# A change to a kernel

A Trainium2 kernel in Tile for eight cores. Each change is traced through the code before it is run; then its result is given, and at the end why.

## The inputs

From the reference program:

~~~python
kernel_name = 'mk_seq_postln_d1_jaxref_r8_99d7b2'
~~~

The reference program's inputs, by name, type and shape, before any split over the cores:

~~~text
L0_attn_x: bfloat16 [32, 256, 128]
L0_attn_qkv_w: bfloat16 [384, 128]
L0_attn_qkv_b: bfloat16 [384]
L0_attn_proj_w: bfloat16 [128, 128]
L0_attn_proj_b: bfloat16 [128]
L0_ffn_ln1_w: bfloat16 [128]
L0_ffn_c_attn_w: bfloat16 [128, 384]
L0_ffn_c_proj_w: bfloat16 [128, 128]
L0_ffn_ln2_w: bfloat16 [128]
L0_ffn_router_w: bfloat16 [128, 8]
L0_ffn_w1: bfloat16 [128, 2048]
L0_ffn_w2: bfloat16 [2048, 128]
~~~

## The kernel

This version passes the check below.

~~~python
import math
import numpy as np
import ml_dtypes
from concourse import mybir
import concourse.bass as bass
BF = mybir.dt.bfloat16
F16 = mybir.dt.float16
F32 = mybir.dt.float32
U32 = mybir.dt.uint32
ALU = mybir.AluOpType
ACTF = mybir.ActivationFunctionType
AX = mybir.AxisListType
NB = 4
SC = 1.0 / math.sqrt(8.0)
EPS = 1e-5
def input_shard_spec():
    return {"L0_attn_x": (("core_a", "core_b", "hbm"), None, None)}
def _consts():
    bf = ml_dtypes.bfloat16
    c = {}
    perm = np.zeros((128, 256), np.float32)
    perm[:, :128] = np.eye(128)
    for i in range(64):
        perm[2 * i + 1, 128 + 2 * i] = -1.0
        perm[2 * i, 128 + 2 * i + 1] = 1.0
    pos = np.arange(256, dtype=np.float64)
    inv = 1.0 / 10000.0 ** (np.arange(0, 8, 2) / 8.0)
    ang = pos[:, None] * inv[None, :]
    cos = np.repeat(np.cos(ang), 2, axis=1)
    sin = np.repeat(np.sin(ang), 2, axis=1)
    cs = np.stack([cos[:, ::1], sin[:, ::1]], 1).reshape(2, 128, 16).transpose(1, 0, 2).reshape(128, 32)
    r = np.arange(128)
    mk = np.zeros((128, 6), np.float32)
    for j in range(2):
        mk[:, j] = (r // 16) % 2 == j
    for j in range(4):
        mk[:, 2 + j] = (r // 8) % 4 == j
    hm = np.zeros((128, 8, 8), np.float32)
    for h in range(8):
        hm[h * 16 : h * 16 + 8, h, :] = 1.0
    iota = np.tile(np.arange(8, dtype=np.float32), (128, 1))
    c["cf"] = np.concatenate([cs, mk, hm.reshape(128, 64), iota], 1).astype(np.float32)
    tri = (r[None, :] >= r[:, None]).astype(np.float32)
    pool = np.zeros((128, 8), np.float32)
    pool[r, r % 8] = 1.0
    ones0 = np.zeros((128, 128), np.float32)
    ones0[0] = 1.0
    c["cb"] = np.concatenate([np.eye(128, dtype=np.float32), perm, ones0], 1).astype(bf)
    c["cb2"] = np.concatenate([np.tile(tri, (1, 4)), pool], 1).astype(bf)
    il = np.zeros((128, 2, 2, 128), np.float16)
    for t in range(2):
        for s in range(2):
            for p in range(128):
                q = 2 * p + s - 128 * t
                if 0 <= q < 128:
                    il[q, t, s, p] = 1.0
    c["ch"] = np.concatenate([np.eye(128, dtype=np.float16), il.reshape(128, 512)], 1)
    return c
def kernel(tc, ins, outs):
    nc = tc.nc
    out = outs[0]
    ins = {k: v[tuple(slice(None) for _ in v.shape)] for k, v in ins.items()}
    x = ins["L0_attn_x"]
    cst = {k: nc.inline_tensor(v, name="c_" + k) for k, v in _consts().items()}
    V, S, G, T, SY = nc.vector, nc.scalar, nc.gpsimd, nc.tensor, nc.sync
    with (
        tc.sbuf_pool(name="const", bufs=1) as cp,
        tc.sbuf_pool(name="pers", bufs=1) as pp,
        tc.sbuf_pool(name="work", bufs=3) as wp,
        tc.sbuf_pool(name="ptile", bufs=6) as ptp,
        tc.sbuf_pool(name="hpool", bufs=6) as hp,
        tc.psum_pool(name="psS", bufs=2) as psS,
        tc.psum_pool(name="psA", bufs=1) as psA,
        tc.psum_pool(name="psM", bufs=2) as psM,
        tc.psum_pool(name="psZ", bufs=1) as psZ,
    ):
        def load(name, ap, shape, dt, eng=SY):
            t = cp.tile(shape, dt, name=name)
            eng.dma_start(out=t[:], in_=ap)
            return t
        xs = pp.tile([128, 8, 128], BF, name="xs")
        xr = x.rearrange("b (t p) c -> p b t c", p=128)
        xsv = xs[:].rearrange("p (b t) c -> p b t c", t=2)
        SY.dma_start(out=xsv[:, 0], in_=xr[:, 0])
        cb = load("cb", cst["cb"][:, :], [128, 512], BF, S)
        qkvw = cp.tile([128, 3, 128], BF, name="qkvw")
        SY.dma_start(out=qkvw[:], in_=ins["L0_attn_qkv_w"].rearrange("(k p) c -> p k c", p=128))
        braw = cp.tile([1, 512], BF, name="braw")
        qkvb = ins["L0_attn_qkv_b"]
        S.dma_start(out=braw[:, 0:384], in_=qkvb.unsqueeze(0))
        cf = load("cf", cst["cf"][:, :], [128, 110], F32, S)
        ch = load("ch", cst["ch"][:, :], [128, 640], F16)
        cb2 = load("cb2", cst["cb2"][:, :], [128, 520], BF)
        SY.dma_start(out=xsv[:, 1:4], in_=xr[:, 1:4])
        ident, perm, ones0 = cb[:, 0:128], cb[:, 128:384], cb[:, 384:512]
        ident16, ilv = ch[:, 0:128], ch[:, 128:640].rearrange("p (t s q) -> p t s q", t=2, s=2)
        csv, mk, hm, iota8 = cf[:, 0:32].rearrange("p (t k d) -> p t k d", t=2, k=2), cf[:, 32:38], cf[:, 38:102], cf[:, 102:110]
        tri, pool8 = cb2[:, 0:512], cb2[:, 512:520]
        bvcol = cp.tile([128, 1], BF, name="bvcol")
        SY.dma_start(out=bvcol[:], in_=qkvb[256:384].unsqueeze(1))
        pw = cp.tile([128, 128], BF, name="pw")
        SY.dma_start(out=pw[:], in_=ins["L0_attn_proj_w"][:, :])
        pbraw = cp.tile([1, 128], BF, name="pbraw")
        SY.dma_start(out=pbraw[:], in_=ins["L0_attn_proj_b"].unsqueeze(0))
        lnw = cp.tile([128, 2], BF, name="lnw")
        SY.dma_start(out=lnw[:, 0:1], in_=ins["L0_ffn_ln1_w"].unsqueeze(1))
        SY.dma_start(out=lnw[:, 1:2], in_=ins["L0_ffn_ln2_w"].unsqueeze(1))
        caw = cp.tile([128, 384], BF, name="caw")
        SY.dma_start(out=caw[:], in_=ins["L0_ffn_c_attn_w"][:, :])
        cpw = cp.tile([128, 128], BF, name="cpw")
        SY.dma_start(out=cpw[:], in_=ins["L0_ffn_c_proj_w"][:, :])
        rtw = cp.tile([128, 8], BF, name="rtw")
        SY.dma_start(out=rtw[:], in_=ins["L0_ffn_router_w"][:, :])
        w1 = cp.tile([128, 2048], BF, name="w1")
        SY.dma_start(out=w1[:], in_=ins["L0_ffn_w1"][:, :])
        w2 = cp.tile([128, 16, 128], BF, name="w2")
        SY.dma_start(out=w2[:], in_=ins["L0_ffn_w2"].rearrange("(k p) c -> p k c", p=128))
        lnwf = cp.tile([128, 2], F32, name="lnwf")
        mhalf = cp.tile([128, 2], F32, name="mhalf")
        econ = cp.tile([128, 2], F32, name="econ")
        caws = cp.tile([128, 384], F16, name="caws")
        w1s = cp.tile([128, 2048], F16, name="w1s")
        rtws = cp.tile([128, 8], F16, name="rtws")
        sh1 = cp.tile([128, 1], F32, name="sh1")
        sh2 = cp.tile([128, 1], F32, name="sh2")
        brow = cp.tile([128, 512], BF, name="brow")
        va = []
        for i in range(8):
            t = pp.tile([128, 2, 16, 9], F16, name=f"va{i}")
            va.append(t)
        rl_all = pp.tile([128, 8, 32], F32, name="rl_all")
        xT = pp.tile([128, 8, 128], BF, name="xT")
        wcat = cp.tile([128, 512], BF, name="wcat")
        wv = cp.tile([128, 128], BF, name="wv")
        pwT = cp.tile([128, 128], F16, name="pwT")
        prow = cp.tile([128, 128], F16, name="prow")
        qka = [pp.tile([128, 2, 32, 16], F16, name=f"qka{i}") for i in range(2)]
        kwa = [pp.tile([128, 2, 16, 16], F16, name=f"kwa{i}") for i in range(2)]
        cna = [pp.tile([128, 2, 16, 16], F16, name=f"cna{i}") for i in range(2)]
        kq1 = [pp.tile([128, 2, 4, 256], F16, name=f"kq1{i}") for i in range(3)]
        kq2 = [pp.tile([128, 4, 256], F16, name=f"kq2{i}") for i in range(4)]
        qms = [pp.tile([128, 2, 2, 256], F16, name=f"qm{i}") for i in range(3)]
        qm2s = [pp.tile([128, 4, 256], F16, name=f"qm2{i}") for i in range(3)]
        x1s = [pp.tile([128, 2, 128], F16, name=f"x1{i}") for i in range(4)]
        xn1T = [pp.tile([128, 2, 128], F16, name=f"xn1T{i}") for i in range(4)]
        xn2T = [pp.tile([128, 2, 128], F16, name=f"xn2T{i}") for i in range(4)]
        z2s = [pp.tile([128, 2, 128], F16, name=f"z2{i}") for i in range(4)]
        gates = [pp.tile([128, 8, 2], F32, name=f"gt{i}") for i in range(4)]
        fins = [pp.tile([128, 2, 128], BF, name=f"fin{i}") for i in range(4)]
        everys = [pp.tile([128, 8, 256], BF, name=f"every{i}") for i in range(4)]
        avs, zps = {}, {}
        def qka_init(i, eng):
            eng.memset(qka[i][:], 0.0)
            eng.memset(qka[i][:, :, 16:32, 8:9], 1.0)
        def rstd(dst, var, n):
            e = wp.tile([128, n], F32, name="rse")
            G.tensor_scalar(out=e[:], in0=var, scalar1=EPS, scalar2=1.0, op0=ALU.add, op1=ALU.mult)
            G.tensor_tensor(out=dst, in0=e[:], in1=mhalf[:, 0:n], op=ALU.pow)
        def prep_late():
            G.memset(prow[:], 0.0)
            G.tensor_copy(out=lnwf[:], in_=lnw[:])
            pt = psM.tile([128, 128], BF, name="m")
            T.transpose(pt[:], pw[:], ident)
            V.tensor_copy(out=pwT[:], in_=pt[:])
            yield
            pt = psM.tile([1, 128], F32, name="m")
            T.matmul(pt[:], lhsT=bvcol[:], rhs=pwT[:], start=True, stop=True)
            V.tensor_tensor(out=prow[0:1, :], in0=pt[:], in1=pbraw[:], op=ALU.add)
            G.tensor_scalar(out=caws[:], in0=caw[:], scalar1=lnwf[:, 0:1], scalar2=1.0, op0=ALU.mult, op1=ALU.mult)
            yield
        def prep_moe():
            G.tensor_scalar(out=rtws[:], in0=rtw[:], scalar1=lnwf[:, 1:2], scalar2=1.0, op0=ALU.mult, op1=ALU.mult)
            for k in range(8):
                G.tensor_scalar(out=w1s[:, 256 * k : 256 * k + 256], in0=w1[:, 256 * k : 256 * k + 256],
                                scalar1=lnwf[:, 1:2], scalar2=1.0, op0=ALU.mult, op1=ALU.mult)
                yield
        def zero(eng, *aps):
            for ap in aps:
                eng.memset(ap, 0.0)
                yield
        def stageA1(b):
            qk, kw, cn, kq, vb = qka[b % 2], kwa[b % 2], cna[b % 2], kq1[b % 3], va[b]
            E = V if b == 0 else G
            copy = S.copy if b < 2 else V.tensor_copy
            pt = psM.tile([128, 2, 128], BF, name="m")
            for t in range(2):
                T.transpose(pt[:, t, :], xs[:, 2 * b + t, :], ident)
            V.tensor_copy(out=xT[:, 2 * b : 2 * b + 2, :], in_=pt[:])
            if b == 0:
                pt = psM.tile([128, 512], F32, name="m")
                for k in range(2):
                    T.matmul(pt[:, 256 * k : 256 * k + 256], lhsT=qkvw[:, k, :], rhs=perm, start=True, stop=True)
                for k in range(2):
                    (V.tensor_copy if k == 0 else S.copy)(
                        out=wcat[:].rearrange("p (s k c) -> p k s c", s=2, k=2)[:, k],
                        in_=pt[:].rearrange("p (k s c) -> p k s c", s=2, k=2)[:, k],
                    )
            yield
            for t in range(2):
                ps = psM.tile([128, 512], F32, name="m")
                T.matmul(ps[:], lhsT=xT[:, 2 * b + t, :], rhs=wcat[:], start=True, stop=False)
                T.matmul(ps[:], lhsT=ones0, rhs=brow[:], start=False, stop=True)
                t1 = wp.tile([128, 32, 8], F32, name="t1")
                t2 = wp.tile([128, 32, 8], F32, name="t2")
                for k, tk in enumerate((t1, t2)):
                    V.tensor_tensor(
                        out=tk[:], in0=ps[:, 256 * k : 256 * k + 256].rearrange("p (h d) -> p h d", d=8),
                        in1=csv[:, t, k, :].unsqueeze(1).to_broadcast([128, 32, 8]), op=ALU.mult)
                E.tensor_tensor(out=qk[:, t, :, 0:8], in0=t1[:], in1=t2[:], op=ALU.add)
                if b > 0:
                    yield
            if b == 0:
                pt = psZ.tile([128, 128], BF, name="z")
                T.transpose(pt[:], qkvw[:, 2, :], ident)
                S.copy(out=wv[:], in_=pt[:])
            kk = qk[:, :, 16:32, 0:8]
            sq = wp.tile([128, 2, 16, 8], F32, name="sq")
            E.tensor_tensor(out=sq[:], in0=kk, in1=kk, op=ALU.mult)
            if b > 0:
                yield
            if b > 1:
                yield
            ps = psM.tile([128, 4, 256], F16, name="m")
            for t in range(2):
                for k in range(4):
                    T.transpose(
                        ps[:, k, 128 * t : 128 * t + 128],
                        qk[:, t, 8 * k : 8 * k + 8, :].rearrange("p h e -> p (h e)"), ident16)
            qkT = wp.tile([128, 4, 256], F16, name="qkT")
            copy(out=qkT[:], in_=ps[:])
            n1 = wp.tile([128, 32], F32, name="n1")
            n2 = wp.tile([128, 32], F32, name="n2")
            n3 = wp.tile([128, 32], F32, name="n3")
            if b > 1:
                yield
            V.tensor_reduce(out=n1[:], in_=sq[:].rearrange("p t h d -> p (t h) d"), axis=AX.X, op=ALU.add)
            V.tensor_tensor(out=n2[:], in0=n1[:], in1=n1[:], op=ALU.mult)
            V.tensor_scalar(out=n3[:], in0=n2[:], scalar1=40000.0, scalar2=None, op0=ALU.add)
            V.reciprocal(out=n3[:], in_=n3[:])
            V.tensor_tensor(out=n2[:], in0=n2[:], in1=n3[:], op=ALU.mult)
            for t in range(2):
                E.tensor_tensor(
                    out=kw[:, t, :, 0:8], in0=qk[:, t, 16:32, 0:8],
                    in1=n2[:, 16 * t : 16 * t + 16].unsqueeze(2).to_broadcast([128, 16, 8]), op=ALU.mult)
            for g in range(4):
                (S.copy if b == 0 else V.tensor_copy)(
                    out=kq[32 * g : 32 * g + 32, :, g, :], in_=qkT[32 * g : 32 * g + 32, 2:4, :])
            yield
            if b > 0:
                yield
            ps = psM.tile([128, 2, 8], F32, name="m")
            for u in range(2):
                for t in range(2):
                    T.matmul(ps[:, u, :], lhsT=kw[:, t, 8 * u : 8 * u + 8, :].rearrange("p h e -> p (h e)"),
                             rhs=pool8, start=(t == 0), stop=(t == 1))
            kg = wp.tile([128, 2, 8, 8], F16, name="kg")
            for u in range(2):
                V.tensor_tensor(
                    out=kg[:, u, :, :], in0=ps[:, u, :].unsqueeze(1).to_broadcast([128, 8, 8]),
                    in1=hm.rearrange("p (h g) -> p h g", g=8), op=ALU.mult)
            if b > 0:
                yield
            ps = psM.tile([128, 2, 2, 64], F32, name="m")
            for t in range(2):
                for u in range(2):
                    T.matmul(ps[:, t, u, :], lhsT=qkT[:, u, 128 * t : 128 * t + 128],
                             rhs=kg[:, u, :, :].rearrange("p h g -> p (h g)"), start=True, stop=True)
            V.tensor_reduce(
                out=cn[:, :, :, 8], in_=ps[:].rearrange("p t u (h g) -> p t (u h) g", g=8),
                axis=AX.X, op=ALU.max, negate=True)
            if b > 0:
                yield
            ps = psM.tile([128, 2, 256], F16, name="m")
            for t in range(2):
                for u in range(2):
                    T.transpose(ps[:, u, 128 * t : 128 * t + 128],
                                cn[:, t, 8 * u : 8 * u + 8, :].rearrange("p h e -> p (h e)"), ident16)
            qc = wp.tile([128, 2, 256], F16, name="qc")
            V.tensor_tensor(out=qc[:], in0=ps[:], in1=qkT[:, 0:2, :], op=ALU.add)
            for j in range(2):
                V.tensor_scalar(out=qms[b % 3][:, :, j, :], in0=qc[:], scalar1=mk[:, j : j + 1], scalar2=None, op0=ALU.mult)
            ps = psM.tile([128, 2, 128], F32, name="m")
            for t in range(2):
                T.matmul(ps[:, t, :], lhsT=xT[:, 2 * b + t, :], rhs=wv[:], start=True, stop=True)
            copy(out=vb[:, :, :, 0:8], in_=ps[:].rearrange("p t (h d) -> p t h d", d=8))
            yield
        def newav(b):
            avs[b] = psA.tile([128, 2, 16, 9], F32, name="av")
        def iterB1(b, i):
            u, g = i // 4, i % 4
            s = psS.tile([128, 2, 512], F32, name="s")
            for kb in range(2):
                T.matmul(s[:, kb, :], lhsT=kq1[b % 3][:, u, g, 128 * kb : 128 * kb + 128],
                         rhs=qms[b % 3][:, u, :, :].rearrange("p j q -> p (j q)"), start=True, stop=True)
            p = ptp.tile([128, 2, 2, 256], BF, name="p")
            S.activation(out=p[:].rearrange("p k j q -> p (k j q)"), in_=s[:].rearrange("p k q -> p (k q)"),
                         func=ACTF.Exp, bias=sh1[:, 0:1], scale=SC)
            def later():
                if i == 0:
                    newav(b)
                av = avs[b]
                for j in range(2):
                    h = 8 * u + 2 * g + j
                    for qb in range(2):
                        for kb in range(2):
                            T.matmul(av[:, qb, h, :], lhsT=p[:, kb, j, 128 * qb : 128 * qb + 128],
                                     rhs=va[b][:, kb, h, :], start=(kb == 0), stop=(kb == 1))
            return later
        def iterB2(b, i):
            g, jp = i // 2, i % 2
            vv, kq = va[4 + b], kq2[b]
            s = psS.tile([128, 1024], F32, name="s")
            q2 = qm2s[b % 3][:, 2 * jp : 2 * jp + 2, :]
            T.matmul(s[:, 0:512].rearrange("p (t j q) -> p t j q", t=2, j=2), lhsT=kq[:, g, 0:128],
                     rhs=q2.rearrange("p j (t q) -> p t j q", t=2), start=True, stop=True)
            T.matmul(s[:, 512:768].rearrange("p (j q) -> p j q", j=2), lhsT=kq[:, g, 128:256],
                     rhs=q2[:, :, 128:256], start=True, stop=True)
            p = ptp.tile([128, 3, 2, 128], BF, name="p")
            S.activation(out=p[:].rearrange("p a j q -> p (a j q)"), in_=s[:, 0:768], func=ACTF.Exp, bias=sh2[:, 0:1], scale=SC)
            if jp == 0:
                V.tensor_tensor(
                    out=p[:, 0:3:2, :, :].rearrange("p a j q -> p a (j q)"),
                    in0=p[:, 0:3:2, :, :].rearrange("p a j q -> p a (j q)"),
                    in1=tri.rearrange("p (a f) -> p a f", a=2), op=ALU.mult)
            else:
                for a in (0, 2):
                    G.affine_select(
                        out=p[:, a, :, :], in_=p[:, a, :, :], pattern=[[0, 2], [1, 128]],
                        compare_op=ALU.is_ge, fill=0.0, base=0, channel_multiplier=-1)
            def later():
                if i == 0:
                    newav(4 + b)
                av = avs[4 + b]
                for j in range(2):
                    h = 4 * g + 2 * jp + j
                    T.matmul(av[:, 0, h, :], lhsT=p[:, 0, j, :], rhs=vv[:, 0, h, :], start=True, stop=True)
                    T.matmul(av[:, 1, h, :], lhsT=p[:, 1, j, :], rhs=vv[:, 0, h, :], start=True, stop=False)
                    T.matmul(av[:, 1, h, :], lhsT=p[:, 2, j, :], rhs=vv[:, 1, h, :], start=False, stop=True)
            return later
        def iterD(b, q):
            xf = xn2T[b][:].rearrange("p t q -> p (t q)")
            s = psS.tile([128, 4, 256], F32, name="s")
            for f in range(4):
                T.matmul(s[:, f, :], lhsT=w1s[:, 128 * (4 * q + f) : 128 * (4 * q + f) + 128], rhs=xf, start=True, stop=True)
            h = hp.tile([128, 4, 256], F16, name="h")
            S.activation(out=h[:].rearrange("p f q -> p (f q)"), in_=s[:].rearrange("p f q -> p (f q)"), func=ACTF.Gelu)
            pr = hp.tile([128, 2, 2, 128], F16, name="pr")
            def later():
                ps = psM.tile([128, 2, 2, 128], F32, name="m")
                for e in range(2):
                    for t in range(2):
                        for f in range(2):
                            T.matmul(ps[:, e, t, :], lhsT=h[:, 2 * e + f, t:256:2],
                                     rhs=w2[:, 4 * q + 2 * e + f, :], start=(f == 0), stop=(f == 1))
                V.tensor_tensor(out=pr[:], in0=ps[:],
                                in1=gates[b][:, 2 * q : 2 * q + 2, :].unsqueeze(3).to_broadcast([128, 2, 2, 128]), op=ALU.mult)
                V.tensor_tensor(out=pr[:, 0], in0=pr[:, 0], in1=pr[:, 1], op=ALU.add)
            def last():
                if q == 0:
                    z = psZ.tile([128, 2, 128], F32, name="z") if b % 2 == 1 else psA.tile([128, 2, 128], F32, name="av")
                    zps[b] = z
                    for s2 in range(2):
                        for t in range(2):
                            T.matmul(z[:, s2, :], lhsT=ilv[:, t, s2, :], rhs=z2s[b][:, t, :], start=(t == 0 and s2 == 0), stop=False)
                z = zps[b]
                T.matmul(z[:].rearrange("p t c -> p (t c)"), lhsT=ident16, rhs=pr[:, 0].rearrange("p t c -> p (t c)"),
                         start=False, stop=(q == 3))
            return later, last
        def attn_norm(av, slot, yT):
            rl = rl_all[:, slot, :].rearrange("p (t h) -> p t h", t=2)
            V.reciprocal(out=rl, in_=av[:, :, :, 8])
            y = wp.tile([128, 2, 128], F16, name="y")
            V.tensor_tensor(
                out=y[:].rearrange("p t (h d) -> p (t h) d", d=8),
                in0=av[:].rearrange("p t h d -> p (t h) d")[:, :, 0:8],
                in1=rl_all[:, slot, :].unsqueeze(2).to_broadcast([128, 32, 8]), op=ALU.mult)
            yield
            ps = psM.tile([128, 2, 128], F16, name="m")
            for t in range(2):
                T.transpose(ps[:, t, :], y[:, t, :], ident16)
            V.tensor_copy(out=yT[:], in_=ps[:])
            yield
        def stats(src):
            st = wp.tile([128, 2, 6], F32, name="st")
            mv = wp.tile([128, 2, 2], F32, name="mv")
            for t in range(2):
                V.bn_stats(out=st[:, t, :], in_=src[:, t, :])
            for t in range(2):
                V.bn_aggr(out=mv[:, t, :], in_=st[:, t, :])
            r = wp.tile([128, 2], F32, name="r")
            rstd(r[:], mv[:, :, 1], 2)
            return mv, r
        def norm(dst, src, mv, r):
            for t in range(2):
                V.tensor_scalar(out=dst[:, t, :], in0=src[:, t, :], scalar1=mv[:, t, 0:1], scalar2=r[:, t : t + 1],
                                op0=ALU.subtract, op1=ALU.mult)
        def stageC1(b):
            yT = wp.tile([128, 2, 128], F16, name="yT")
            yield from attn_norm(avs[b], 2 * b, yT)
            z = psZ.tile([128, 2, 128], F32, name="z")
            for t in range(2):
                T.matmul(z[:, t, :], lhsT=yT[:, t, :], rhs=pwT[:], start=True, stop=False)
                T.matmul(z[:, t, :], lhsT=ident, rhs=xs[:, 2 * b + t, :], start=False, stop=False)
                T.matmul(z[:, t, :], lhsT=ones0, rhs=prow[:], start=False, stop=True)
            mv, r = stats(z)
            v2 = wp.tile([128, 2], F32, name="v2")
            G.tensor_tensor(out=v2[:], in0=r[:], in1=r[:], op=ALU.mult)
            G.tensor_tensor(out=v2[:], in0=v2[:], in1=mv[:, :, 1], op=ALU.mult)
            r2 = wp.tile([128, 2], F32, name="r2")
            rstd(r2[:], v2[:], 2)
            yield
            yield
            yield
            x1 = x1s[b]
            norm(x1, z, mv, r)
            xn = wp.tile([128, 2, 128], F16, name="xn")
            yield
            yield
            yield
            for t in range(2):
                V.tensor_scalar(out=xn[:, t, :], in0=x1[:, t, :], scalar1=r2[:, t : t + 1], scalar2=None, op0=ALU.mult)
            yield
            ps = psM.tile([128, 2, 128], F16, name="m")
            for t in range(2):
                T.transpose(ps[:, t, :], xn[:, t, :], ident16)
            xt = xn1T[b]
            V.tensor_copy(out=xt[:], in_=ps[:])
            yield
            xf = xt[:].rearrange("p t q -> p (t q)")
            ps = psM.tile([128, 2, 256], F32, name="m")
            for k in range(2):
                T.matmul(ps[:, k, :], lhsT=caws[:, 128 * k : 128 * k + 128], rhs=xf, start=True, stop=True)
            qk2 = wp.tile([128, 2, 256], F16, name="qk2")
            V.tensor_copy(out=qk2[:], in_=ps[:])
            for g in range(4):
                V.tensor_copy(out=kq2[b][32 * g : 32 * g + 32, g, :], in_=qk2[32 * g : 32 * g + 32, 1, :])
            for j in range(4):
                V.tensor_scalar(out=qm2s[b % 3][:, j, :], in0=qk2[:, 0, :], scalar1=mk[:, 2 + j : 3 + j], scalar2=None, op0=ALU.mult)
            yield
            ps = psM.tile([128, 2, 128], F32, name="m")
            for t in range(2):
                T.matmul(ps[:, t, :], lhsT=xt[:, t, :], rhs=caws[:, 256:384], start=True, stop=True)
            V.tensor_copy(out=va[4 + b][:, :, :, 0:8], in_=ps[:].rearrange("p t (h d) -> p t h d", d=8))
            yield
        def stageC2(b):
            yT = wp.tile([128, 2, 128], F16, name="yT")
            yield from attn_norm(avs[4 + b], 2 * b + 1, yT)
            z = psZ.tile([128, 2, 128], F32, name="z")
            for t in range(2):
                T.matmul(z[:, t, :], lhsT=yT[:, t, :], rhs=cpw[:], start=True, stop=False)
                T.matmul(z[:, t, :], lhsT=ident16, rhs=x1s[b][:, t, :], start=False, stop=True)
            mv, r = stats(z)
            V.tensor_tensor(out=z2s[b][:], in0=z[:], in1=x1s[b][:], op=ALU.add)
            yield
            yield
            yield
            xn = wp.tile([128, 2, 128], F16, name="xn")
            norm(xn, z, mv, r)
            yield
            ps = psM.tile([128, 2, 128], F16, name="m")
            for t in range(2):
                T.transpose(ps[:, t, :], xn[:, t, :], ident16)
            xt = xn2T[b]
            V.tensor_copy(out=xt[:], in_=ps[:])
            yield
            ps = psM.tile([128, 2, 8], F32, name="m")
            for t in range(2):
                T.matmul(ps[:, t, :], lhsT=xt[:].rearrange("p t q -> p (t q)")[:, t:256:2], rhs=rtws[:], start=True, stop=True)
            lg = wp.tile([128, 2, 8], F32, name="lg")
            V.tensor_copy(out=lg[:], in_=ps[:])
            mx = wp.tile([128, 2, 8], F32, name="mx")
            ix = wp.tile([128, 2, 8], U32, name="ix")
            for t in range(2):
                V.max(out=mx[:, t, :], in_=lg[:, t, :])
            d = wp.tile([128, 2], F32, name="gd")
            V.tensor_tensor(out=d[:], in0=mx[:, :, 1], in1=mx[:, :, 0], op=ALU.subtract)
            e2 = wp.tile([128, 2], F32, name="ge")
            G.tensor_tensor(out=e2[:], in0=econ[:], in1=d[:], op=ALU.pow)
            for t in range(2):
                V.max_index(out=ix[:, t, :], in_max=mx[:, t, :], in_values=lg[:, t, :])
            ixf = wp.tile([128, 2, 2], F32, name="ixf")
            V.tensor_copy(out=ixf[:], in_=ix[:, :, 0:2])
            yield
            if b < 3:
                yield
            g = wp.tile([128, 2, 2], F32, name="gg")
            g1 = wp.tile([128, 2], F32, name="g1")
            V.tensor_scalar(out=g1[:], in0=e2[:], scalar1=1.0, scalar2=None, op0=ALU.add)
            V.reciprocal(out=g[:, :, 0], in_=g1[:])
            V.tensor_tensor(out=g[:, :, 1], in0=e2[:], in1=g[:, :, 0], op=ALU.mult)
            gt = gates[b]
            gb = wp.tile([128, 8, 2], F32, name="gb")
            for t in range(2):
                G.tensor_scalar(out=gt[:, :, t], in0=iota8, scalar1=ixf[:, t, 0:1], scalar2=g[:, t, 0:1], op0=ALU.is_equal, op1=ALU.mult)
                G.tensor_scalar(out=gb[:, :, t], in0=iota8, scalar1=ixf[:, t, 1:2], scalar2=g[:, t, 1:2], op0=ALU.is_equal, op1=ALU.mult)
            G.tensor_tensor(out=gt[:], in0=gt[:], in1=gb[:], op=ALU.add)
            yield
        def stageE(b):
            mv, r = stats(zps[b])
            yield
            yield
            norm(fins[b], zps[b], mv, r)
            yield
            send(b)
            yield
        def send(b):
            every, fin = everys[b], fins[b]
            with tc.collective(replica_groups=[list(range(8))], shared_outs=[every[:]], sems=1) as cc:
                (recv,) = cc.sems
                cc.remote_dma_broadcast_einops(
                    every[:], fin[:].rearrange("p t c -> p (t c)"), remote_sem=recv, repeat="R p f -> S p R f")
                cc.wait_inc(recv, 16, acquire=[every[:]])
        def store(b):
            ov = out[:, :, :].rearrange("(r b) (p t) c -> b p r (t c)", b=NB, t=2)
            SY.dma_start(out=ov[b, :, 0:4], in_=everys[b][:, 0:4])
            SY.dma_start(out=ov[b, :, 4:8], in_=everys[b][:, 4:8])
        ET = mybir.EngineType
        with tc.manual_schedule(engines={ET.PE, ET.Activation, ET.DVE, ET.Pool}):
            G.memset(brow[:], 0.0)
            qka_init(0, V)
            G.memset(kwa[0][:], 0.0)
            G.memset(cna[0][:], 0.0)
            V.memset(kq1[0][:], 0.0)
            G.memset(sh1[:], -25.0)
            G.memset(sh2[:], -20.0)
            G.memset(mhalf[:], -0.5)
            G.memset(econ[:], math.e)
            for i in range(4):
                G.memset(va[i][:, :, :, 8:9], 1.0)
            S.copy(out=brow[0:1, 0:256], in_=braw[:, 0:256])
            S.mul(out=brow[0:1, 256:512:2], in_=braw[:, 1:256:2], mul=-1.0)
            S.copy(out=brow[0:1, 257:512:2], in_=braw[:, 0:256:2])
            qka_init(1, G)
            G.memset(kwa[1][:], 0.0)
            G.memset(cna[1][:], 0.0)
            a0, a1 = stageA1(0), stageA1(1)
            next(a0)
            next(a0)
            G.memset(kq1[1][:], 0.0)
            for _ in a0:
                next(a1, None)
            stream = [("B1", b, i) for b in range(4) for i in range(8)]
            stream += [("B2", b, i) for b in range(4) for i in range(8)]
            stream += [("D", b, i) for b in range(4) for i in range(4)]
            starts = {0: [a1, zero(G, kq1[2][:]), prep_late()], 1: [stageA1(2)], 6: [prep_moe()], 9: [stageA1(3)],
                      14: [zero(G, *(kq2[i][:] for i in range(4)))]}
            for b in range(4):
                starts.setdefault(8 * b + 10, []).append(stageC1(b))
                starts.setdefault(42 + 8 * b, []).append(stageC2(b))
                starts.setdefault(64 + 4 * b + 8, []).append(stageE(b))
            for i in range(4, 8):
                G.memset(va[i][:, :, :, 8:9], 1.0)
            due, active = {}, []
            it = 0
            while it < len(stream) or active or any(k >= it for k in due) or any(k >= it for k in starts):
                if it < len(stream):
                    kind, b, i = stream[it]
                    if kind == "D":
                        l1, l2 = iterD(b, i)
                        due.setdefault(it + 2, []).append(l1)
                        due.setdefault(it + 4, []).append(l2)
                    else:
                        l = (iterB1 if kind == "B1" else iterB2)(b, i)
                        due.setdefault(it + (3 if i == 0 else 2), []).append(l)
                for f in due.pop(it, []):
                    f()
                active += starts.pop(it, [])
                for g in list(active):
                    try:
                        next(g)
                    except StopIteration:
                        active.remove(g)
                it += 1
        for b in range(NB):
            store(b)
~~~

## The check

Each version is built for the chip and then run in the instruction-level simulator with its race detector on. The run must end, and the outputs must be finite and agree with the reference within bounds. A version can fail by a data race, a semaphore race, a deadlock, NaN or inf, wrong values, a read of memory that it has not written, or a refusal by the build. The simulator fills memory that was never written with NaN and refuses most reads of bytes that still belong to an earlier tile. Tile gives a tile its slot at its first write; tiles of one tag take their slots in the order in which the code first writes them, while other ready work may be reordered; a deadlock over slots is found when the kernel is built.

## Change 1, to the kernel above

~~~diff
--- before.py
+++ after.py
@@ -279,6 +279,8 @@
             V.tensor_tensor(out=qc[:], in0=ps[:], in1=qkT[:, 0:2, :], op=ALU.add)
             for j in range(2):
                 V.tensor_scalar(out=qms[b % 3][:, :, j, :], in0=qc[:], scalar1=mk[:, j : j + 1], scalar2=None, op0=ALU.mult)
+            if b > 1:
+                yield
             ps = psM.tile([128, 2, 128], F32, name="m")
             for t in range(2):
                 T.matmul(ps[:, t, :], lhsT=xT[:, 2 * b + t, :], rhs=wv[:], start=True, stop=True)
@@ -317,16 +319,17 @@
                      rhs=q2[:, :, 128:256], start=True, stop=True)
             p = ptp.tile([128, 3, 2, 128], BF, name="p")
             S.activation(out=p[:].rearrange("p a j q -> p (a j q)"), in_=s[:, 0:768], func=ACTF.Exp, bias=sh2[:, 0:1], scale=SC)
-            if jp == 0:
-                V.tensor_tensor(
-                    out=p[:, 0:3:2, :, :].rearrange("p a j q -> p a (j q)"),
-                    in0=p[:, 0:3:2, :, :].rearrange("p a j q -> p a (j q)"),
-                    in1=tri.rearrange("p (a f) -> p a f", a=2), op=ALU.mult)
-            else:
-                for a in (0, 2):
-                    G.affine_select(
-                        out=p[:, a, :, :], in_=p[:, a, :, :], pattern=[[0, 2], [1, 128]],
-                        compare_op=ALU.is_ge, fill=0.0, base=0, channel_multiplier=-1)
+            def mask():
+                if jp == 0:
+                    V.tensor_tensor(
+                        out=p[:, 0:3:2, :, :].rearrange("p a j q -> p a (j q)"),
+                        in0=p[:, 0:3:2, :, :].rearrange("p a j q -> p a (j q)"),
+                        in1=tri.rearrange("p (a f) -> p a f", a=2), op=ALU.mult)
+                else:
+                    for a in (0, 2):
+                        G.affine_select(
+                            out=p[:, a, :, :], in_=p[:, a, :, :], pattern=[[0, 2], [1, 128]],
+                            compare_op=ALU.is_ge, fill=0.0, base=0, channel_multiplier=-1)
             def later():
                 if i == 0:
                     newav(4 + b)
@@ -336,7 +339,7 @@
                     T.matmul(av[:, 0, h, :], lhsT=p[:, 0, j, :], rhs=vv[:, 0, h, :], start=True, stop=True)
                     T.matmul(av[:, 1, h, :], lhsT=p[:, 1, j, :], rhs=vv[:, 0, h, :], start=True, stop=False)
                     T.matmul(av[:, 1, h, :], lhsT=p[:, 2, j, :], rhs=vv[:, 1, h, :], start=False, stop=True)
-            return later
+            return later, mask
         def iterD(b, q):
             xf = xn2T[b][:].rearrange("p t q -> p (t q)")
             s = psS.tile([128, 4, 256], F32, name="s")
@@ -546,7 +549,7 @@
                       14: [zero(G, *(kq2[i][:] for i in range(4)))]}
             for b in range(4):
                 starts.setdefault(8 * b + 10, []).append(stageC1(b))
-                starts.setdefault(42 + 8 * b, []).append(stageC2(b))
+                starts.setdefault(42 + 8 * b + (b < 3), []).append(stageC2(b))
                 starts.setdefault(64 + 4 * b + 8, []).append(stageE(b))
             for i in range(4, 8):
                 G.memset(va[i][:, :, :, 8:9], 1.0)
@@ -560,8 +563,12 @@
                         due.setdefault(it + 2, []).append(l1)
                         due.setdefault(it + 4, []).append(l2)
                     else:
-                        l = (iterB1 if kind == "B1" else iterB2)(b, i)
-                        due.setdefault(it + (3 if i == 0 else 2), []).append(l)
+                        if kind == "B1":
+                            l, lag = iterB1(b, i), 2
+                        else:
+                            (l, m), lag = iterB2(b, i), 3
+                            due.setdefault(it + 1, []).append(m)
+                        due.setdefault(it + lag + (i == 0), []).append(l)
                 for f in due.pop(it, []):
                     f()
                 active += starts.pop(it, [])
~~~

### Trace

1. Hunks in order.
   - `stageA1`: a new `if b > 1: yield` sits between the `qms` writes and the V projection. It moves the `psM` tile of the last block and the `va[b]` columns 0:8 by one trip.
   - `iterB2`: the causal mask becomes a closure `mask()` over `p`, `jp` and `tri`.
   - The return value becomes `later, mask`.
   - `stageC2(b)` starts at `42 + 8 * b + (b < 3)`: trips 43, 51, 59 and 66.
   - The driver: B1 keeps lag 2 and B2 gets lag 3, with one more for `i == 0`; the mask is due at `it + 1`. Tags touched by timing: `p` (6 slots), `av` (1), `z` (1), `m` (2) and the work tags (3).

2. Stage A trips. `stageA1(2)` joins at trip 1: `xT` at 1, t=0 at 2, t=1 at 3, `sq` at 4, an empty trip at 5, `qkT` at 6, norms and `kq` at 7, an empty trip at 8, `kg` at 9, `cn` at 10, `qms[2]` at 11, and `va[2]` now at 12 instead of 11. Is `va[2]` written before its first reader? B1(2) starts at 16 and its first `later` runs at 16+3 = 19. `stageA1(3)` joins at 9, so `qms[0]` comes at 19 and `va[3]` at 20, while B1(3) starts at 24 and reads V at 27. The old readers of `qms[0]` are B1(0), trips 0 to 7. Margin remains on both sides.

3. Does anything in `stageA1` stay open across the new yield? The `m` tile before it (the transposed `cn`) is consumed by the `qc` add, and `qc` by the two `qms` writes, all before the yield. The next `ps` gets its slot only at its matmul, and `copy` reads it in the same trip. So no `m` slot is held over a trip, and `xT` and `wv` are persistent. For b of 0 and 1 the yield is not taken, so the `next(a0)`/`next(a1, None)` preamble keeps its step count.

4. The closure. `p` and `jp` are locals of one `iterB2` call and are not rebound after the closure is made, so each mask edits its own tile. `(l, m), lag = iterB2(b, i), 3` unpacks ((later, mask), 3) properly, and `iterB1` still returns one function. Operands are unchanged: the DVE multiply has SBUF inputs `p` and `tri`, both starting at partition 0, and the Pool select touches SBUF only.

5. Is every mask issued before the matmuls that read its tile? For B2(0):
   - i=0 at trip 32: exp at 32, mask at 33, `later` at 32+3+1 = 36.
   - i=1 at 33: mask at 34, `later` at 36.
   - i=4 at 36: mask at 37, `later` at 39.
   - i=7 at 39: mask at 40, `later` at 42.

   The last one, b=3 i=7 at trip 63, has its mask due at 64 and `later` at 66. The loop pops `due` at every trip, stream D still runs there, and the keys are always in the future. The mask always precedes the reader by two trips or more, so the recorded order is exp, mask, PE read, with Tile supplying the semaphores.

6. Does `newav` come before the other users of `avs[4+b]`? At trip 36+8b the list holds the i=0 `later` (appended at 32+8b), then the i=1 `later` (33+8b), then the mask of 35+8b. The i=0 function runs first and creates the tile. No `later` of that batch runs earlier, since i=2 is due at 37+8b. At the batch boundary, the masks due at 40+8b belong to the previous batch and touch only `p`.

7. The `p` tag has six slots. Lifetimes are longer now; can an exp wait on a slot released only by a matmul that is emitted later? The worst trip is 36+8b: when its exp is emitted, the tiles of 32, 33, 34, 35 and 36 (+8b) are open, which is five. The sixth-previous tile, 30+8b, had its `later` at 33+8b (for b=0 it is a B1 tile, at 32). In general tile it-6 is released by it-2 at the latest. Every slot wait points backward in emission order, so no cycle forms with the engines held to program order.

8. The single `av` slot.
   - B1(3) finishes at 31+2 = 33, `stageC1(3)` reads `avs[3]` at 34, and `newav(4)` is at 36.
   - B2(b) finishes at 42+8b. `stageC2(b)` for b<3 performs both reads (the reciprocal and the multiply, before its first yield) at 43+8b, and `newav(5+b)` is at 44+8b, one trip later.
   - For b=3 the last `later` and `stageC2(3)` share trip 66. The loop runs `due` functions before `active += starts.pop(it, [])` and the `next(g)` calls, so the normaliser comes after the last matmul.
   - D(0) takes the slot through its q=0 `last` at 64+4 = 68, two trips after the read at 66.

   The tightest gap is one trip, and it has the right sign.

9. The single `z` slot. `stageC1(3)` starts at 34, writes `z` at 36 and last reads it in `norm` at 39. `stageC2(0)` writes it at 45 and reads it until 48; `stageC2(1)` at 53 to 56; `stageC2(2)` at 61 to 64; `stageC2(3)`, unmoved, at 68 to 71. D(1) opens its `z` at 68+4 = 72. No intervals overlap, and nothing of another holder is emitted inside one.

10. Consumers of the shifted C2.
    - b=0: `xn2T[0]` at 49 and gates at 52; D(0) reads them at 64 and 66.
    - b=2: `xn2T[2]` at 65 and gates at 68; D(2) starts at 72 and reads gates at 74.
    - b=3: `xn2T[3]` at 72 and gates at 74; D(3) starts at 76.

    `z2s[3]` is written at 68 and read by D(3) at 80. All writes come first.

11. Work tags with three slots. `mv` and `r` of C2(2) live from 61 to 64, of C2(3) from 68 to 71, and of E(0) from 72 to 74. The gate tags of C2(2) live from 66 to 68 and those of C2(3) from 73. `xn` of C1(3) is written at 42 and read at 43; C2(0) writes its own at 48. At most two tiles of a tag are open at once.

12. Engine queues. On VectorE the deferred mask is queued behind stage work of its own trip and ahead of that of the next. It waits on an exp of the previous trip, which needs a `psS` slot freed by an earlier exp. On GpSimd the two selects touch separate `a` blocks of one tile. The second `psS` user still waits only on older exps, and no wait points to a later instruction. PSUM flags are untouched: each `av` group opens and closes before the next starts in that bank, and the PSUM page states that TensorE writes land in issue order.

13. Weighing. No fault was met. The riskiest new access is the read of `avs[4+b]` at 43+8b, one trip before `newav(5+b)`; the line `starts.setdefault(42 + 8 * b + (b < 3), [])` together with lag `3 + (i == 0)` closes it, and the due-before-active order closes b=3 at 66. The longer-lived `p` tiles fit six slots with five open. The forecast is a pass.

Verdict before the run: it passes the check (chance of passing: 95 in 100).

### Result

The version passed the check.

## Why change 1 passed

A near version deadlocked:

~~~text
concourse.bass_interp.DeadlockException: Deadlock detected!
Tile z_1984 (needed by I-1985, InstMatmult from kernel.py::367) is waiting for a slot of tag 'z' (without tag= or offset=, a tile's tag is its name) of pool 'psZ' (bufs=1); all of that tag's slots are held by z_1920.
If the tiles on a line above must be live at the same time, raise bufs= for their tag or give some of them another tag.
Core 0, ins I-1986, InstMatmult from kernel.py::367 deadlocked waiting for instruction I-1985, InstMatmult from kernel.py::367 to start in instruction I-1986
[cut]
~~~

From that version to this one:

~~~diff
--- before.py
+++ after.py
@@ -550,5 +550,5 @@
             for b in range(4):
                 starts.setdefault(8 * b + 10, []).append(stageC1(b))
-                starts.setdefault(43 + 8 * b, []).append(stageC2(b))
+                starts.setdefault(42 + 8 * b + (b < 3), []).append(stageC2(b))
                 starts.setdefault(64 + 4 * b + 8, []).append(stageE(b))
             for i in range(4, 8):
~~~

The place most easily broken is the single `z` slot of `psZ`, where `stageC2(3)` hands over to D(1). `stageC2` first writes `z` two trips after it starts and reads it last in `norm(xn, z, mv, r)`, five trips after. D(1) opens its own `z` in the q == 0 `last`, at trip 68 + 4 = 72.

With `42 + 8 * b + (b < 3)`, b = 3 starts at 66, so its tile lives from 68 to 71 and is done one trip earlier.

The near version's `43 + 8 * b` differs for b = 3 only: start 67, tile from 69 to 72. In trip 72 the `due` functions run before `next(g)`, so D(1)'s `z` matmul is queued ahead of that `norm`. Next on the PE queue come D(1) q == 2's matmuls in `later`. Their VectorE multiply waits for them, and the `norm` that would free the slot stands behind that multiply. PE waits for VectorE and VectorE for PE.

The message says that `z_1984`, needed by matmul I-1985, waits for the slot held by `z_1920`. Counted from the diff's line numbers, line 367 is the `ilv` matmul of `last`, so the waiting tile is D(1)'s; by the trips above the holder is `stageC2(3)`'s. The rule, one slot and first writes in code order, comes from the code, the check and the message.

The trace in hindsight. The forecast was right. Step 9 decided it: `stageC2(3)` holds `z` from 68 to 71 and D(1) opens its own at 72; both recount correctly. Step 13 named the `av` handover as riskiest and left out this equally narrow one-trip gap, which the near version closes.

Step 12 is false in "queued behind stage work of its own trip": the mask runs from `due.pop(it, [])` before `next(g)`, so it stands ahead of that trip's stage work and behind the previous trip's. The conclusion survives.

The pass settles, at the build, that the six `p` slots suffice and, in the simulator, that the mask order holds. Nothing here was run on a chip.

To carry over. When a stage in a hand-ordered schedule is moved by a trip, recompute for every `b` the first write and last read of each bufs=1 tag against the next holder, including which of the two is emitted first within the same trip.
